# A change to a kernel

A Trainium2 kernel in Tile. Each change is traced through the code before it is run; then its result is given, and at the end why.

## The inputs

The reference program's inputs, by name, type and shape:

~~~text
x: float32 [16, 1024, 256]
adj: int32 [16, 1024, 1024]
L0_gnn_Wq: float32 [256, 256]
L0_gnn_bq: float32 [256]
L0_gnn_Wk: float32 [256, 256]
L0_gnn_bk: float32 [256]
L0_gnn_Wv: float32 [256, 256]
L0_gnn_bv: float32 [256]
L0_gnn_Wo: float32 [256, 256]
L0_gnn_bo: float32 [256]
L1_gnn_a_0: float32 [256, 1]
L1_gnn_a_1: float32 [256, 1]
L1_gnn_a_2: float32 [256, 1]
L1_gnn_a_3: float32 [256, 1]
~~~

## The kernel

This version passes the check below.

~~~python
from contextlib import ExitStack
import concourse.bass as bass
import concourse.tile as tile
from concourse import mybir
from concourse.masks import make_identity
from concourse._compat import with_exitstack
F32 = mybir.dt.float32
F32R = mybir.dt.float32r
BF16 = mybir.dt.bfloat16
I32 = mybir.dt.int32
U16 = mybir.dt.uint16
AF = mybir.ActivationFunctionType
ALU = mybir.AluOpType
AX = mybir.AxisListType
P = 128
HEADS = 8
HD = 32
GROUP = 4
N_KINDS = 4
EPS = 1e-5
SLOPE = 0.2
NEG_INF = -9000000000000000.0
MASKED = -1e30
KIND = 1
FLOOR = 1e28
@with_exitstack
def gnn_kernel(
    ctx: ExitStack,
    tc: tile.TileContext,
    x: bass.AP,
    adj: bass.AP,
    wq: bass.AP,
    bq: bass.AP,
    wk: bass.AP,
    bk: bass.AP,
    wv: bass.AP,
    bv: bass.AP,
    wo: bass.AP,
    bo: bass.AP,
    a_0: bass.AP,
    a_1: bass.AP,
    a_2: bass.AP,
    a_3: bass.AP,
    out: bass.AP,
):
    nc = tc.nc
    B, N, D = x.shape
    NT = N // P
    NC = D // P
    SCALE = HD ** (-0.5)
    HALF = 512
    LAG = NT + 1
    LEAD = NT + 1
    const = ctx.enter_context(tc.tile_pool(name="const", bufs=1))
    graph = ctx.enter_context(tc.tile_pool(name="graph", bufs=2))
    keys = ctx.enter_context(tc.tile_pool(name="keys", bufs=1))
    work = ctx.enter_context(tc.tile_pool(name="work", bufs=2))
    ptp = ctx.enter_context(tc.tile_pool(name="ptp", bufs=5))
    dram = ctx.enter_context(tc.tile_pool(name="dram", bufs=2, space=bass.MemoryType.DRAM))
    small = ctx.enter_context(tc.tile_pool(name="small", bufs=4))
    ps_s = ctx.enter_context(tc.tile_pool(name="ps_s", bufs=1, space=bass.MemoryType.PSUM))
    ps_e = ctx.enter_context(tc.tile_pool(name="ps_e", bufs=1, space=bass.MemoryType.PSUM))
    ps_tr = ctx.enter_context(tc.tile_pool(name="ps_tr", bufs=2, space=bass.MemoryType.PSUM))
    ps_acc = ctx.enter_context(tc.tile_pool(name="ps_acc", bufs=2, space=bass.MemoryType.PSUM))
    ident = const.tile([P, P], F32, name="ident")
    make_identity(nc, ident)
    bq_t = const.tile([P, NC], F32, name="bq_t")
    bk_t = const.tile([P, NC], F32, name="bk_t")
    a_t = const.tile([P, NC, N_KINDS], F32, name="a_t")
    with nc.allow_non_contiguous_dma(reason="a few hundred elements, once"):
        nc.sync.dma_start(out=bq_t, in_=bq.rearrange("(c p) -> p c", p=P))
        nc.sync.dma_start(out=bk_t, in_=bk.rearrange("(c p) -> p c", p=P))
        for k, a in enumerate((a_0, a_1, a_2, a_3)):
            nc.sync.dma_start(out=a_t[:, :, k], in_=a.rearrange("(c p) o -> p (c o)", p=P))
    bv_t = const.tile([P, D], F32, name="bv_t")
    bo_t = const.tile([P, D], F32, name="bo_t")
    nc.sync.dma_start(out=bv_t, in_=bv.partition_broadcast(P))
    nc.sync.dma_start(out=bo_t, in_=bo.partition_broadcast(P))
    def transposed_weight(w, name):
        rows = work.tile([P, NC, D], F32, tag="p", name=f"{name}_rows", bufs=4)
        nc.sync.dma_start(out=rows, in_=w.rearrange("(c p) f -> p c f", p=P))
        wt = const.tile([P, NC, D], F32, name=name)
        tr = ps_tr.tile([P, 4, P], F32, tag="tr", name=f"{name}_tr")
        for fc in range(NC):
            for oc in range(NC):
                nc.tensor.transpose(tr[:, fc * NC + oc, :], rows[:, oc, fc * P : (fc + 1) * P], ident)
        nc.vector.tensor_copy(wt.rearrange("p c f -> p (c f)"), tr.rearrange("p c f -> p (c f)"))
        return wt
    wqT = transposed_weight(wq, "wqT")
    wkT = transposed_weight(wk, "wkT")
    wvT = transposed_weight(wv, "wvT")
    woT = transposed_weight(wo, "woT")
    def norm_of(mv, n, tag):
        g = nc.gpsimd
        shape = [P, n]
        ve = small.tile(shape, F32, tag=f"ve{tag}")
        g.tensor_scalar(ve, mv[:, :, 1], EPS, None, ALU.add)
        half = small.tile(shape, F32, tag=f"half{tag}")
        g.tensor_scalar(half, ve, -0.5, None, ALU.mult)
        first = small.tile(shape, I32, tag=f"first{tag}")
        g.tensor_scalar(first, ve.bitcast(I32), -0.5, float(0x5F3759DF), ALU.mult, ALU.add)
        r = small.tile(shape, F32, tag=f"r{tag}")
        g.tensor_copy(r, first.bitcast(F32))
        for _ in range(3):
            sq = small.tile(shape, F32, tag=f"sq{tag}")
            g.tensor_tensor(sq, r, r, ALU.mult)
            g.tensor_tensor(sq, sq, half, ALU.mult)
            g.tensor_scalar(sq, sq, 1.5, None, ALU.add)
            g.tensor_tensor(r, r, sq, ALU.mult)
        shift = small.tile(shape, F32, tag=f"shift{tag}")
        g.tensor_tensor(shift, mv[:, :, 0], r, ALU.mult)
        g.tensor_scalar(shift, shift, -1.0, None, ALU.mult)
        return r, shift
    def stats_of(xt, mv):
        st = small.tile([P, nc.vector.BN_STATS_DIM], F32, tag="bnst")
        nc.vector.bn_stats(out=st, in_=xt)
        nc.vector.bn_aggr(out=mv, in_=st)
    qds, kds, vs, keysets = {}, {}, {}, {}
    class Piece:
        def __init__(self, b, first, n=1):
            self.b, self.first, self.n = b, first, n
            self.cols = slice(first * P, (first + n) * P)
            self.tags = ("xin", "h0", "hT", "hi", "lo") if n == 1 else ("adj", "p", "qt", "p", "p")
        def buffer(self, i, shape, dtype=F32, bufs=2):
            tag = self.tags[i]
            return work.tile(shape, dtype, tag=tag, name=tag, bufs=4 if tag == "p" else bufs)
        def load(self):
            self.x = self.buffer(0, [P, self.n, D])
            nc.sync.dma_start(
                out=self.x, in_=x[self.b, self.cols, :].rearrange("(t p) d -> p t d", p=P)
            )
        def stats(self):
            mv = small.tile([P, self.n, nc.vector.BN_AGGR_DIM], F32, tag=f"mv0{self.n}")
            for t in range(self.n):
                stats_of(self.x[:, t, :], mv[:, t, :])
            self.norm = norm_of(mv, self.n, f"0{self.n}")
        def normed(self):
            r, shift = self.norm
            self.h = self.buffer(1, [P, self.n, D])
            for t in range(self.n):
                nc.scalar.activation(
                    self.h[:, t, :], self.x[:, t, :], AF.Relu,
                    bias=shift[:, t : t + 1], scale=r[:, t : t + 1],
                )
        def turn(self):
            self.hT = self.buffer(2, [P, NC, self.n * P])
            for c in range(NC):
                if c == 0 or self.n > 1:
                    tr = ps_acc.tile([P, NC if self.n == 1 else self.n, P], F32, tag="acc", name="trn0")
                for t in range(self.n):
                    nc.tensor.transpose(
                        tr[:, c if self.n == 1 else t, :], self.h[:, t, c * P : (c + 1) * P], ident
                    )
                if self.n > 1:
                    nc.scalar.copy(self.hT[:, c, :], tr.rearrange("p t n -> p (t n)"))
            if self.n == 1:
                nc.scalar.copy(self.hT, tr)
        def project(self, which, oc):
            wT, bias = ((wkT, bk_t), (wqT, bq_t))[which]
            b, w = self.b, self.n * P
            if b not in kds:
                kds[b] = dram.tile([NC, GROUP, 2, 2, HD, N], F32, tag="kd", name=f"kd_{b}")
            if b not in qds and which == 1:
                qds[b] = dram.tile([NC, GROUP, 2, HD, N], F32, tag="qd", name=f"qd_{b}")
            ps = ps_acc.tile([P, w], F32, tag="acc", name="proj")
            for fc in range(NC):
                nc.tensor.matmul(
                    ps,
                    lhsT=wT[:, fc, oc * P : (oc + 1) * P],
                    rhs=self.hT[:, fc, :],
                    start=(fc == 0),
                    stop=(fc == NC - 1),
                )
            hi = self.buffer(3, [P, w], F32R, 4)
            lo = self.buffer(4, [P, w], F32R, 4)
            nc.scalar.activation(hi, ps, AF.Identity, bias=bias[:, oc : oc + 1])
            nc.vector.scalar_tensor_tensor(
                lo, ps, bias[:, oc : oc + 1], hi.bitcast(F32), ALU.add, ALU.subtract
            )
            for part, src in enumerate((hi, lo)):
                rows = src.bitcast(F32)
                if which == 0:
                    for twice in range(2):
                        nc.sync.dma_start(out=kds[b][oc, :, part, twice, :, self.cols], in_=rows)
                else:
                    nc.sync.dma_start(out=qds[b][oc, :, part, :, self.cols], in_=rows)
        def values(self):
            b = self.b
            if b not in vs:
                vs[b] = graph.tile([P, NT, D], F32, tag="v", name=f"v_{b}")
            for t in range(self.n):
                ps = ps_acc.tile([P, D], F32, tag="acc", name="vproj")
                for fc in range(NC):
                    nc.tensor.matmul(
                        ps,
                        lhsT=self.hT[:, fc, t * P : (t + 1) * P],
                        rhs=wvT[:, fc, :],
                        start=(fc == 0),
                        stop=(fc == NC - 1),
                    )
                nc.vector.tensor_tensor(vs[b][:, self.first + t, :], ps, bv_t, ALU.add)
    def load_key(b, h):
        kt = keys.tile([P, N], F32R, tag=f"k{h}", name=f"k{h}_{b}")
        nc.sync.dma_start(
            out=kt.bitcast(F32),
            in_=kds[b][h // GROUP, h % GROUP].rearrange("l w d n -> (l w d) n"),
        )
        keysets.setdefault(b, {})[h] = kt
    h1s, h1Ts, x1ds = {}, {}, {}
    kinds_seen = const.tile([P, B * NT], F32, name="kinds_seen")
    class Attend:
        def __init__(self, b, t):
            self.b, self.t = b, t
            self.rows = slice(t * P, (t + 1) * P)
            self.probs, self.turned = {}, {}
        def load_queries(self):
            self.qt = work.tile([P, HEADS, P], F32R, tag="qt")
            for twice in range(2):
                nc.sync.dma_start(
                    out=self.qt[twice * 2 * HD : (twice + 1) * 2 * HD].bitcast(F32),
                    in_=qds[self.b].rearrange("c r l d n -> (l d) (c r) n")[:, :, self.rows],
                )
        def load(self):
            self.adj = work.tile([P, N], I32, tag="adj")
            nc.sync.dma_start(out=self.adj, in_=adj[self.b, self.rows, :])
            self.xb = work.tile([P, D], F32, tag="xb")
            nc.sync.dma_start(out=self.xb, in_=x[self.b, self.rows, :])
        def mask(self):
            code = work.tile([P, N], BF16, tag="code0", bufs=1)
            nc.gpsimd.tensor_scalar(code, self.adj, 5.0, -1.0, ALU.min, ALU.max)
            nc.gpsimd.tensor_tensor(self.xb, self.xb, bo_t, ALU.add)
            self.code = code
        def flag(self):
            return kinds_seen[:, self.b * NT + self.t : self.b * NT + self.t + 1]
        def mask_scores(self):
            code = self.code
            nc.vector.tensor_reduce(self.flag(), code, AX.X, ALU.max)
            self.neg = work.tile([P, N], BF16, tag="neg")
            nc.vector.tensor_scalar(self.neg, code, 0.0, MASKED, ALU.is_equal, ALU.mult)
            self.sums = small.tile([P, HEADS], F32, tag="sums")
            self.oT = work.tile([P, NC, P], F32, tag="oT")
        def scores(self, h):
            self.ps = ps_s.tile([P, N], F32, tag="s", name="s")
            for nh in range(N // HALF):
                cols = slice(nh * HALF, (nh + 1) * HALF)
                nc.tensor.matmul(
                    self.ps[:, cols],
                    lhsT=self.qt[:, h, :],
                    rhs=keysets[self.b][h][:, cols],
                    start=True,
                    stop=True,
                )
        def softmax_max(self, h):
            p = work.tile([P, N], F32, tag="p", bufs=4)
            self.nmx = small.tile([P, 1], F32, tag="nmx")
            nc.vector.tensor_tensor_reduce(
                out=p, in0=self.ps, in1=self.neg, scale=-SCALE, scalar=FLOOR,
                op0=ALU.add, op1=ALU.min, accum_out=self.nmx,
            )
            self.probs[h] = p
        def softmax_exp(self, h):
            p = self.probs[h]
            nc.scalar.activation(
                p, p, AF.Exp, bias=self.nmx, scale=-1.0, accum_out=self.sums[:, h : h + 1]
            )
        def turn(self, h, half):
            if half == 0:
                self.turned[h] = ptp.tile([P, NT, P], F32, tag="pT", name="pT")
            turn_half(self.probs[h], self.turned[h], half)
        def reciprocals(self, g):
            rec = small.tile([P, GROUP], F32, tag="rec")
            nc.vector.tensor_scalar(rec, self.sums[:, g * GROUP : (g + 1) * GROUP], 1e-30, None, ALU.max)
            nc.vector.reciprocal(rec, rec)
            self.wide = work.tile([P, GROUP, HD], F32, tag="wide", bufs=1)
            nc.vector.tensor_copy(self.wide, rec.unsqueeze(2).to_broadcast([P, GROUP, HD]))
        def turn_reciprocals(self):
            wide = self.wide
            tr = ps_acc.tile([P, P], F32, tag="acc", name="trr")
            nc.tensor.transpose(tr, wide.rearrange("p g d -> p (g d)"), ident)
            self.recT = work.tile([P, P], F32, tag="recT", bufs=1)
            nc.scalar.copy(self.recT, tr)
        def combine(self, g):
            heads = range(g * GROUP, (g + 1) * GROUP)
            self.o = ps_acc.tile([P, P], F32, tag="acc", name="o")
            for j in range(NT):
                for h in heads:
                    r = slice((h % GROUP) * HD, (h % GROUP + 1) * HD)
                    nc.tensor.matmul(
                        self.o[r, :],
                        lhsT=vs[self.b][:, j, h * HD : (h + 1) * HD],
                        rhs=self.turned[h][:, j, :],
                        start=(j == 0),
                        stop=(j == NT - 1),
                    )
        def combined(self, g):
            nc.vector.tensor_tensor(self.oT[:, g, :], self.o, self.recT, ALU.mult)
        def output(self):
            self.y = ps_acc.tile([P, D], F32, tag="acc", name="y")
            for g in range(NC):
                nc.tensor.matmul(
                    self.y, lhsT=self.oT[:, g, :], rhs=woT[:, g, :], start=(g == 0), stop=(g == NC - 1)
                )
        def residual(self):
            if self.t == 0:
                h1s[self.b] = graph.tile([P, NT, D], F32, tag="h1", name=f"h1_{self.b}")
                h1Ts[self.b] = graph.tile([P, NC, N], F32, tag="h1T", name=f"h1T_{self.b}")
            self.x1 = work.tile([P, D], F32, tag="x1")
            nc.vector.tensor_tensor(self.x1, self.y, self.xb, ALU.add)
            mv = small.tile([P, 1, nc.vector.BN_AGGR_DIM], F32, tag="mv1")
            stats_of(self.x1, mv[:, 0, :])
            self.norm = norm_of(mv, 1, "1")
            if self.t == 0:
                x1ds[self.b] = dram.tile([N, D], F32, tag=f"x1d{self.b}", name=f"x1d_{self.b}", bufs=1)
            nc.sync.dma_start(out=x1ds[self.b][self.rows, :], in_=self.x1)
        def normed(self):
            r, shift = self.norm
            nc.scalar.activation(
                h1s[self.b][:, self.t, :], self.x1, AF.Relu, bias=shift[:, 0:1], scale=r[:, 0:1]
            )
        def turn_normed(self):
            tr = ps_acc.tile([P, NC, P], F32, tag="acc", name="trn")
            for c in range(NC):
                nc.tensor.transpose(tr[:, c, :], h1s[self.b][:, self.t, c * P : (c + 1) * P], ident)
            nc.scalar.copy(h1Ts[self.b][:, :, self.rows], tr)
    def turn_half(p, pT, half, copy=nc.scalar.copy):
        tr = ps_tr.tile([P, 4, P], F32, tag="tr", name="trp")
        for j in range(4):
            jj = half * 4 + j
            nc.tensor.transpose(tr[:, j, :], p[:, jj * P : (jj + 1) * P], ident)
        copy(pT[:, half * 4 : half * 4 + 4, :], tr)
    class Edges:
        def __init__(self, b, t):
            self.b, self.t = b, t
            self.rows = slice(t * P, (t + 1) * P)
        def load(self):
            self.adj = work.tile([P, N], I32, tag="adj")
            nc.sync.dma_start(out=self.adj, in_=adj[self.b, self.rows, :])
        def prepare(self):
            self.code = work.tile([P, N], BF16, tag="code1", bufs=1)
            nc.gpsimd.tensor_scalar(self.code, self.adj, 5.0, 0.0, ALU.min, ALU.max)
            self.ha = work.tile([P, NC, P], F32, tag="ha")
            for c in range(NC):
                nc.gpsimd.tensor_scalar(
                    self.ha[:, c], h1Ts[self.b][:, c, self.rows], a_t[:, c, 0:1], 0.0, ALU.mult, ALU.add
                )
        def mask(self):
            self.neg = work.tile([P, N], BF16, tag="neg1", bufs=1)
            nc.vector.tensor_scalar(self.neg, self.code, float(KIND), MASKED, ALU.not_equal, ALU.mult)
        def score(self, nh):
            cols = slice(nh * HALF, (nh + 1) * HALF)
            if nh == 0:
                self.e = ps_e.tile([P, N], F32, tag="e", name="e")
            for c in range(NC):
                nc.tensor.matmul(
                    self.e[:, cols],
                    lhsT=self.ha[:, c, :],
                    rhs=h1Ts[self.b][:, c, cols],
                    start=(c == 0),
                    stop=(c == NC - 1),
                )
        def softmax_max(self):
            self.sel = work.tile([P, N], F32, tag="sel", bufs=1)
            top = small.tile([P, 1], F32, tag="top")
            nc.vector.tensor_tensor_reduce(
                out=self.sel, in0=self.e, in1=self.neg, scale=-1.0, scalar=3e38,
                op0=ALU.add, op1=ALU.min, accum_out=top,
            )
            self.nmx = small.tile([P, 1], F32, tag="nmx1")
            nc.vector.scalar_tensor_tensor(self.nmx, top, SLOPE, top, ALU.mult, ALU.min)
            nc.vector.scalar_tensor_tensor(self.sel, self.sel, SLOPE, self.sel, ALU.mult, ALU.min)
        def softmax_exp(self):
            self.total = small.tile([P, 1], F32, tag="total")
            nc.scalar.activation(
                self.sel, self.sel, AF.Exp, bias=self.nmx, scale=-1.0, accum_out=self.total
            )
            self.x1 = work.tile([P, D], F32, tag="x1b")
            nc.sync.dma_start(out=self.x1, in_=x1ds[self.b][self.rows, :])
        def turn(self, half):
            if half == 0:
                self.pT = ptp.tile([P, NT, P], F32, tag="pT1", name="pT1", bufs=1)
            turn_half(self.sel, self.pT, half, nc.vector.tensor_copy)
        def gather(self, half):
            if half == 0:
                self.o = ps_e.tile([P, D], F32, tag="e", name="o1")
            for j in range(half * NT // 2, (half + 1) * NT // 2):
                nc.tensor.matmul(
                    self.o, lhsT=self.pT[:, j, :], rhs=h1s[self.b][:, j, :],
                    start=(j == 0), stop=(j == NT - 1),
                )
        def store(self):
            rec = small.tile([P, 1], F32, tag="rec1")
            nc.vector.reciprocal(rec, self.total)
            ot = work.tile([P, D], F32, tag="ot")
            nc.vector.scalar_tensor_tensor(ot, self.o, rec, self.x1, ALU.mult, ALU.add)
            nc.sync.dma_start(out=out[self.b, self.rows, :], in_=ot)
    def layer_1_of_kinds(b):
        h1 = graph.tile([P, NT, D], F32, tag="h1", name=f"h1g_{b}")
        h1T = graph.tile([P, NC, N], F32, tag="h1T", name=f"h1Tg_{b}")
        for t in range(NT):
            rows = slice(t * P, (t + 1) * P)
            xt = work.tile([P, D], F32, tag="x1")
            nc.sync.dma_start(out=xt, in_=x1ds[b][rows, :])
            mv = small.tile([P, 1, nc.vector.BN_AGGR_DIM], F32, tag="mv1")
            stats_of(xt, mv[:, 0, :])
            r, shift = norm_of(mv, 1, "1")
            nc.scalar.activation(h1[:, t, :], xt, AF.Relu, bias=shift[:, 0:1], scale=r[:, 0:1])
            tr = ps_acc.tile([P, NC, P], F32, tag="acc", name="trn")
            for c in range(NC):
                nc.tensor.transpose(tr[:, c, :], h1[:, t, c * P : (c + 1) * P], ident)
            nc.scalar.copy(h1T[:, :, rows], tr)
        for t in range(NT):
            rows = slice(t * P, (t + 1) * P)
            at = work.tile([P, N], I32, tag="adj")
            nc.sync.dma_start(out=at, in_=adj[b, rows, :])
            xt = work.tile([P, D], F32, tag="x1b")
            nc.sync.dma_start(out=xt, in_=x1ds[b][rows, :])
            code = work.tile([P, N], BF16, tag="code1", bufs=1)
            nc.gpsimd.tensor_scalar(code, at, 5.0, 0.0, ALU.min, ALU.max)
            sel = work.tile([P, N], F32, tag="sel", bufs=1)
            nc.vector.memset(sel, NEG_INF)
            for k in range(N_KINDS):
                ha = work.tile([P, NC, P], F32, tag="ha")
                for c in range(NC):
                    nc.gpsimd.tensor_scalar(
                        ha[:, c], h1T[:, c, rows], a_t[:, c, k : k + 1], 0.0, ALU.mult, ALU.add
                    )
                is_k = work.tile([P, N], U16, tag="neg")
                nc.vector.tensor_scalar(is_k, code, float(k + 1), None, ALU.is_equal)
                e = ps_e.tile([P, N], F32, tag="e", name="eg")
                for nh in range(N // HALF):
                    cols = slice(nh * HALF, (nh + 1) * HALF)
                    for c in range(NC):
                        nc.tensor.matmul(
                            e[:, cols], lhsT=ha[:, c, :], rhs=h1T[:, c, cols],
                            start=(c == 0), stop=(c == NC - 1),
                        )
                nc.vector.copy_predicated(sel, is_k, e)
            nc.vector.scalar_tensor_tensor(sel, sel, SLOPE, sel, ALU.mult, ALU.max)
            nmx = small.tile([P, 1], F32, tag="nmx1")
            nc.vector.tensor_reduce(nmx, sel, AX.X, ALU.max, negate=True)
            total = small.tile([P, 1], F32, tag="total")
            nc.scalar.activation(sel, sel, AF.Exp, bias=nmx, scale=1.0, accum_out=total)
            pT = ptp.tile([P, NT, P], F32, tag="pT1", name="pT1g", bufs=1)
            for half in range(2):
                turn_half(sel, pT, half)
            o = ps_acc.tile([P, D], F32, tag="acc", name="og")
            for j in range(NT):
                nc.tensor.matmul(o, lhsT=pT[:, j, :], rhs=h1[:, j, :], start=(j == 0), stop=(j == NT - 1))
            rec = small.tile([P, 1], F32, tag="rec1")
            nc.vector.reciprocal(rec, total)
            ot = work.tile([P, D], F32, tag="ot")
            nc.vector.scalar_tensor_tensor(ot, o, rec, xt, ALU.mult, ALU.add)
            nc.sync.dma_start(out=out[b, rows, :], in_=ot)
    def attend_of(s):
        return Attend(*divmod(s, NT)) if 0 <= s < B * NT else None
    def edges_of(s):
        s -= LAG
        return Edges(*divmod(s, NT)) if 0 <= s < B * NT else None
    def piece_of(s):
        s += LEAD
        return Piece(*divmod(s, NT)) if s < B * NT else None
    with tc.manual_schedule():
        first = [Piece(0, 0, 4), Piece(0, 4, 4), Piece(1, 0)]
        for piece in first:
            piece.load()
        for piece in first:
            piece.stats()
            piece.normed()
        for piece in first:
            piece.turn()
            for which in range(2):
                for oc in range(NC):
                    piece.project(which, oc)
            piece.values()
        now, edge, piece = attend_of(0), None, piece_of(0)
        now.load_queries()
        for h in range(HEADS):
            load_key(0, h)
        now.load()
        now.mask()
        now.mask_scores()
        piece.load()
        was, piece_was = None, None
        for s in range(B * NT + LAG):
            b, t = divmod(s, NT)
            nxt, edge_nxt, piece_nxt = attend_of(s + 1), edges_of(s + 1), piece_of(s + 1)
            for h in range(HEADS):
                turning, th = (now, h - 2) if h >= 2 else (was, HEADS + h - 2)
                if now:
                    now.scores(h)
                    if t == NT - 1 and b + 1 < B:
                        load_key(b + 1, h)
                if h == 1 and was:
                    was.reciprocals(1)
                if h == 3 and was:
                    was.combined(1)
                if h == 5 and now:
                    now.reciprocals(0)
                if h == 7 and now:
                    now.combined(0)
                if now:
                    now.softmax_max(h)
                if turning:
                    turning.turn(th, 0)
                if h < 2 and edge:
                    edge.score(h)
                if h == 2 and was:
                    was.turn_reciprocals()
                if h == 3 and was:
                    was.output()
                if h == 4 and edge:
                    edge.turn(0)
                if h == 5 and edge:
                    edge.gather(0)
                if h == 6 and now:
                    now.turn_reciprocals()
                if h == 7 and edge:
                    edge.gather(1)
                if turning:
                    turning.turn(th, 1)
                if now:
                    now.softmax_exp(h)
                if h < 2 and piece_was:
                    piece_was.project(1, h)
                if h == 2 and was:
                    was.combine(1)
                if h == 3 and piece_was:
                    piece_was.values()
                if h == 4 and edge:
                    edge.turn(1)
                if h == 4 and piece:
                    piece.turn()
                if h == 5 and piece:
                    piece.project(0, 0)
                if h == 6 and now:
                    now.combine(0)
                if h == 7 and was:
                    was.turn_normed()
                if h == 7 and piece:
                    piece.project(0, 1)
                if h == 0 and piece:
                    piece.stats()
                if h == 2 and edge:
                    edge.softmax_max()
                if h == 2 and piece:
                    piece.normed()
                if h == 3 and edge:
                    edge.softmax_exp()
                if h == 3 and was:
                    was.residual()
                if h == 6 and was:
                    was.normed()
                if h == 7 and edge:
                    edge.store()
                if h == 1:
                    if edge_nxt:
                        edge_nxt.load()
                    if nxt:
                        nxt.load()
                if h == 2:
                    if piece_nxt:
                        piece_nxt.load()
                    if edge_nxt:
                        edge_nxt.prepare()
                if h == 4:
                    if edge_nxt:
                        edge_nxt.mask()
                    if nxt:
                        nxt.mask()
                if h == 5 and nxt:
                    nxt.load_queries()
                if h == 6 and nxt:
                    nxt.mask_scores()
            was, now = now, nxt
            edge = edge_nxt
            piece_was, piece = piece, piece_nxt
        seen = small.tile([P, B], F32, tag="seen", bufs=1)
        nc.vector.tensor_reduce(seen, kinds_seen.rearrange("p (b t) -> p b t", t=NT), AX.X, ALU.max)
        seen_d = dram.tile([P, B], F32, tag="seen_d", name="seen_d", bufs=1)
        nc.sync.dma_start(out=seen_d, in_=seen)
        row = small.tile([1, P, B], F32, tag="row", bufs=1)
        nc.sync.dma_start(out=row, in_=seen_d.rearrange("p b -> (p b)").unsqueeze(0))
        top = small.tile([1, B + 1], F32, tag="tops", bufs=1)
        nc.vector.tensor_reduce(top[:, :B], row.rearrange("o p b -> o b p"), AX.X, ALU.max)
        nc.vector.tensor_reduce(top[:, B : B + 1], top[:, :B], AX.X, ALU.max)
        other = small.tile([1, B + 1], I32, tag="other", bufs=1)
        nc.vector.tensor_scalar(other, top, KIND + 0.5, None, ALU.is_gt)
    def found(i):
        return nc.values_load(
            other[0:1, i : i + 1], min_val=0, max_val=1,
            skip_runtime_bounds_check_because="the result of a comparison is 0 or 1",
        )
    with tc.If(found(B) > 0):
        for b in range(B):
            with tc.If(found(b) > 0):
                layer_1_of_kinds(b)
_INS = [
    "x", "adj",
    "L0_gnn_Wq", "L0_gnn_bq", "L0_gnn_Wk", "L0_gnn_bk", "L0_gnn_Wv", "L0_gnn_bv", "L0_gnn_Wo", "L0_gnn_bo",
    "L1_gnn_a_0", "L1_gnn_a_1", "L1_gnn_a_2", "L1_gnn_a_3",
]
def kernel(**inputs):
    import numpy as np
    import concourse.bacc as bacc
    from concourse.bass_utils import run_bass_kernel_spmd
    nc = bacc.Bacc("TRN2", target_bir_lowering=False, num_devices=1)
    arrays, args = {}, []
    for name in _INS:
        a = np.ascontiguousarray(inputs[name])
        arrays[f"in_{name}"] = a
        args.append(nc.dram_tensor(f"in_{name}", a.shape, mybir.dt.from_np(a.dtype), kind="ExternalInput").ap())
    shape = inputs["x"].shape
    args.append(nc.dram_tensor("out_0", shape, F32, kind="ExternalOutput").ap())
    with tile.TileContext(nc) as tc:
        gnn_kernel(tc, *args)
    r = run_bass_kernel_spmd(nc, [arrays], core_ids=[0])
    return r.results[0]["out_0"]
~~~

## The check

Each version is built for the chip and then run in the instruction-level simulator with its race detector on. The run must end, and the outputs must be finite and agree with the reference within bounds. A version can fail by a data race, a semaphore race, a deadlock, NaN or inf, wrong values, a read of memory that it has not written, or a refusal by the build. The simulator fills memory that was never written with NaN and refuses most reads of bytes that still belong to an earlier tile. Tile gives a tile its slot at its first write; tiles of one tag take their slots in the order in which the code first writes them, while other ready work may be reordered; a deadlock over slots is found when the kernel is built.

## Change 1, to the kernel above

~~~diff
--- before.py
+++ after.py
@@ -120,9 +120,11 @@
         def __init__(self, b, first, n=1):
             self.b, self.first, self.n = b, first, n
             self.cols = slice(first * P, (first + n) * P)
-            self.tags = ("xin", "h0", "hT", "hi", "lo") if n == 1 else ("adj", "p", "qt", "p", "p")
+            self.tags = ("xin", "h0", "hT", "hi", "lo") if n == 1 else ("adj", "pT", "qt", "p", "p")
         def buffer(self, i, shape, dtype=F32, bufs=2):
             tag = self.tags[i]
+            if tag == "pT":
+                return ptp.tile(shape, dtype, tag=tag, name=tag)
             return work.tile(shape, dtype, tag=tag, name=tag, bufs=4 if tag == "p" else bufs)
         def load(self):
             self.x = self.buffer(0, [P, self.n, D])
@@ -172,24 +174,30 @@
                     stop=(fc == NC - 1),
                 )
             hi = self.buffer(3, [P, w], F32R, 4)
+            nc.scalar.activation(hi, ps, AF.Identity, bias=bias[:, oc : oc + 1])
+            self.projected = (which, oc, ps, bias, hi)
+        def split(self):
+            which, oc, ps, bias, hi = self.projected
+            b, w = self.b, self.n * P
             lo = self.buffer(4, [P, w], F32R, 4)
-            nc.scalar.activation(hi, ps, AF.Identity, bias=bias[:, oc : oc + 1])
             nc.vector.scalar_tensor_tensor(
                 lo, ps, bias[:, oc : oc + 1], hi.bitcast(F32), ALU.add, ALU.subtract
             )
             for part, src in enumerate((hi, lo)):
                 rows = src.bitcast(F32)
+                queue = nc.scalar if self.n > 1 and part == 1 else nc.sync
                 if which == 0:
                     for twice in range(2):
-                        nc.sync.dma_start(out=kds[b][oc, :, part, twice, :, self.cols], in_=rows)
+                        queue.dma_start(out=kds[b][oc, :, part, twice, :, self.cols], in_=rows)
                 else:
-                    nc.sync.dma_start(out=qds[b][oc, :, part, :, self.cols], in_=rows)
+                    queue.dma_start(out=qds[b][oc, :, part, :, self.cols], in_=rows)
         def values(self):
             b = self.b
             if b not in vs:
                 vs[b] = graph.tile([P, NT, D], F32, tag="v", name=f"v_{b}")
             for t in range(self.n):
                 ps = ps_acc.tile([P, D], F32, tag="acc", name="vproj")
+                self.vproj = ps
                 for fc in range(NC):
                     nc.tensor.matmul(
                         ps,
@@ -198,7 +206,10 @@
                         start=(fc == 0),
                         stop=(fc == NC - 1),
                     )
-                nc.vector.tensor_tensor(vs[b][:, self.first + t, :], ps, bv_t, ALU.add)
+                if self.n > 1:
+                    self.biased(t)
+        def biased(self, t=0):
+            nc.vector.tensor_tensor(vs[self.b][:, self.first + t, :], self.vproj, bv_t, ALU.add)
     def load_key(b, h):
         kt = keys.tile([P, N], F32R, tag=f"k{h}", name=f"k{h}_{b}")
         nc.sync.dma_start(
@@ -252,21 +263,19 @@
                 )
         def softmax_max(self, h):
             p = work.tile([P, N], F32, tag="p", bufs=4)
-            self.nmx = small.tile([P, 1], F32, tag="nmx")
+            nmx = small.tile([P, 1], F32, tag="nmx")
             nc.vector.tensor_tensor_reduce(
                 out=p, in0=self.ps, in1=self.neg, scale=-SCALE, scalar=FLOOR,
-                op0=ALU.add, op1=ALU.min, accum_out=self.nmx,
+                op0=ALU.add, op1=ALU.min, accum_out=nmx,
             )
-            self.probs[h] = p
+            self.probs[h] = (p, nmx)
         def softmax_exp(self, h):
-            p = self.probs[h]
-            nc.scalar.activation(
-                p, p, AF.Exp, bias=self.nmx, scale=-1.0, accum_out=self.sums[:, h : h + 1]
-            )
+            p, nmx = self.probs[h]
+            nc.scalar.activation(p, p, AF.Exp, bias=nmx, scale=-1.0, accum_out=self.sums[:, h : h + 1])
         def turn(self, h, half):
             if half == 0:
                 self.turned[h] = ptp.tile([P, NT, P], F32, tag="pT", name="pT")
-            turn_half(self.probs[h], self.turned[h], half)
+            turn_half(self.probs[h][0], self.turned[h], half)
         def reciprocals(self, g):
             rec = small.tile([P, GROUP], F32, tag="rec")
             nc.vector.tensor_scalar(rec, self.sums[:, g * GROUP : (g + 1) * GROUP], 1e-30, None, ALU.max)
@@ -460,18 +469,20 @@
         s += LEAD
         return Piece(*divmod(s, NT)) if s < B * NT else None
     with tc.manual_schedule():
-        first = [Piece(0, 0, 4), Piece(0, 4, 4), Piece(1, 0)]
-        for piece in first:
+        first = [Piece(0, 0, 4), Piece(0, 4, 4)]
+        piece_was = Piece(1, 0)
+        for piece in (*first, piece_was):
             piece.load()
-        for piece in first:
+        for piece in (*first, piece_was):
             piece.stats()
             piece.normed()
         for piece in first:
             piece.turn()
+        for piece in first:
             for which in range(2):
                 for oc in range(NC):
                     piece.project(which, oc)
-            piece.values()
+                    piece.split()
         now, edge, piece = attend_of(0), None, piece_of(0)
         now.load_queries()
         for h in range(HEADS):
@@ -480,16 +491,31 @@
         now.mask()
         now.mask_scores()
         piece.load()
-        was, piece_was = None, None
+        for early in first:
+            early.values()
+        piece_was.turn()
+        for oc in range(NC):
+            piece_was.project(0, oc)
+            piece_was.split()
+        was = None
         for s in range(B * NT + LAG):
             b, t = divmod(s, NT)
             nxt, edge_nxt, piece_nxt = attend_of(s + 1), edges_of(s + 1), piece_of(s + 1)
             for h in range(HEADS):
+                ending, eh = (now, h - 1) if h >= 1 else (was, HEADS - 1)
                 turning, th = (now, h - 2) if h >= 2 else (was, HEADS + h - 2)
                 if now:
                     now.scores(h)
                     if t == NT - 1 and b + 1 < B:
                         load_key(b + 1, h)
+                if h == 0 and piece_was and s > 0:
+                    piece_was.split()
+                if h in (1, 2) and piece_was:
+                    piece_was.split()
+                if h == 4 and piece_was:
+                    piece_was.biased()
+                if h == 6 and piece:
+                    piece.split()
                 if h == 1 and was:
                     was.reciprocals(1)
                 if h == 3 and was:
@@ -500,6 +526,8 @@
                     now.combined(0)
                 if now:
                     now.softmax_max(h)
+                if ending:
+                    ending.softmax_exp(eh)
                 if turning:
                     turning.turn(th, 0)
                 if h < 2 and edge:
@@ -518,8 +546,6 @@
                     edge.gather(1)
                 if turning:
                     turning.turn(th, 1)
-                if now:
-                    now.softmax_exp(h)
                 if h < 2 and piece_was:
                     piece_was.project(1, h)
                 if h == 2 and was:
~~~

### Trace

1. The hunks in order.
 - `Piece.tags`: for n=4, `h0` moves from tag "p" (work) to "pT" (ptp, 5 slots). hT stays on "qt".
 - `project` keeps the matmul and `hi`; the new `split` makes `lo` and the DRAM stores. For n=4, `lo` goes out on the scalar queue.
 - `values`/`biased`: for n=1 the bias add becomes a separate call.
 - `softmax_max`/`softmax_exp`: `nmx` is kept per head in `probs`.
 - Prologue: Piece(1,0) becomes `piece_was`. Both large pieces turn first, then project and split. `early.values()` moves behind `load_queries`, `load_key`, `load`, `mask` and `mask_scores`.
 - Loop: adds `split` at h=0,1,2,6, `biased` at h=4, and `softmax_exp` one head later.

2. Shapes. HEADS*HD = 256, so D=256 and NC=2. `turn_half` covers 8 blocks, so NT=8 and N=1024. The large `h0` is [128,4,256] F32, 4096 B per partition. The pT tile [128,8,128] F32 is also 4096 B. No slot grows. Two `h0` tiles are live out of five slots, and both end with `turn()`. Closed.

3. Does `probs` as a tuple reach every reader? `turn` uses `self.probs[h][0]`, and `softmax_exp` unpacks `p, nmx`. Tag "nmx" has 4 slots with two live. Closed.

4. Late exp. At h=1 `ending` is (now, 0). At h=2 exp(1) runs, then turn(0). At the next s, h=0 gives (was, 7), then turn of head 6. `reciprocals(0)` at h=5 reads sums 0..3, and exp(3) ran at h=4. `reciprocals(1)` at h=1 of the next step reads sums 4..7, and exp(7) ran at h=0. Tag "p" holds heads h, h-1 and h-2, three of four slots. At s=128 (B=16) `now` is None and `was` still supplies head 7. Closed.

5. Is each `projected` consumed before it is overwritten? At s=0, `piece_was` = Piece(1,0) has already split (0,0) and (0,1), and `s > 0` skips h=0. Then project(1,0) at h=0 is split at h=1, and project(1,1) at h=1 is split at h=2. For `piece`, project(0,0) at h=5 is split at h=6. Project(0,1) at h=7 is split by `piece_was` at the next h=0. Each one is paired.

6. Could the keys of batch 1 be loaded before they are stored? Piece 15 is `piece` at s=6. Its oc=0 keys are stored at s=6, h=6. Its oc=1 keys are stored at s=7, h=0, after `load_key(1, 0)` is written. That load reads `kds[b][0, 0]`, i.e. oc=0 only. The first load with oc=1 is h=4. Queries oc=0 and oc=1 are stored at s=7, h=1 and h=2, and `nxt.load_queries()` comes at h=5. Closed.

7. "acc" slots (2) in the loop. h=2: the held projection is split first, then trr is taken and copied out, then o. h=3: `combined(1)` releases o, then y and vproj are live, two. y goes in `residual` at h=3, vproj in `biased` at h=4 before `piece.turn()`. h=7: `combined(0)` frees o, then trn (copied) and the projection. The order of calls never needs a third slot. Closed.

8. The two DMA queues for hi and lo. SP and ACT both issue plain copies, which is legal HWDGE use. The stores write different `part` indices of one DRAM tile, and the key loads depend on both. Tile tracks those accesses. No transpose or cast is involved. Closed.

9. Now the moved `values`. It reads `lhsT=self.hT[:, fc, t * P : (t + 1) * P]`. For n=4, hT comes from `self.buffer(2, ...)` with tag "qt" and `bufs=2`:
 - Piece(0,0).hT takes qt slot 0, written in `turn()`.
 - Piece(0,4).hT takes qt slot 1, written in `turn()`.
 - `self.qt = work.tile([P, HEADS, P], F32R, tag="qt")` in `now.load_queries()` is the third tile.
 Before the change both `values()` calls preceded `load_queries`, so both slots could drain. Now `for early in first: early.values()` stands after it. Can slot 0 be released without `values`? No: a tile's release depends on all its accessors, and the four values blocks of Piece(0,0) read this hT.

10. Is that only a delay, since PE could run `values` while the SP queue waits? With each engine in the written order:
 - SP: the qt DMAs stand ahead of the key loads and ahead of `nc.sync.dma_start(out=self.adj, ...)` of `now.load()`.
 - GpSimd: `mask` needs adj.
 - DVE: `nc.vector.tensor_reduce(self.flag(), code, AX.X, ALU.max)` in `mask_scores` needs code, and stands ahead of every add of `values`.
 - PE: vproj t=0 and t=1 take the two "acc" slots. t=2 needs t=0's slot, which `self.biased(t)` on DVE frees.
 The Trainium skill's PSUM page says the VectorE queue is strict FIFO, so an add placed behind the reduce cannot overtake it.

11. The ring: qt DMA waits for hT slot 0; slot 0 waits for the t=3 matmuls; t=2 and t=3 wait for the adds on DVE; the adds wait behind `mask_scores`; that waits for `mask`; that waits for the adj DMA; that sits behind the qt DMA on SP. It closes. A scheduler that allocates strictly in written order stops even sooner, at the third "qt" tile.

12. Could reordering break the ring? If the adds were hoisted above `mask_scores`, or the adj load above the qt load, `values` would finish and slot 0 would free. Other ready work may be reordered in general, but this block is under `with tc.manual_schedule():`, whose body is not printed. The loop's sizes fit the written order exactly. At h=6, heads 0..3 await `combine(0)` while turn(4) takes the fifth pT slot. At h=2, heads 4..7 plus the new head 0 again make five. That supports, without proving, that written order is kept.

13. The other late prologue pieces. `piece_was.turn()` uses tag "hT" with its own two slots, and its "h0" and "xin" tiles have two slots for Piece(1,0) and Piece(1,1). Nothing more is found there.

14. Weighing. The loop changes hold in index, slot and order. The one fault is the third "qt" tile, first written before the last readers of the first. In written order it is a certain slot cycle, found at build before any data exists. The remaining doubt is whether manual scheduling still reorders. The forecast is a deadlock over the "qt" slots.

Verdict before the run: it deadlocks (chance of passing: 19 in 100).

### Result

The version deadlocked.

~~~text
DeadlockException: Deadlock detected!
Tile qt_378 (needed by I-379, InstDMACopy from kernel.py::230) is waiting for a slot of tag 'qt' (without tag= or offset=, a tile's tag is its name) of pool 'work' (bufs=2); all of that tag's slots are held by qt_270, qt_283.
Tile vproj_420 (needed by I-421, InstMatmult from kernel.py::202) is waiting for a slot of tag 'acc' of pool 'ps_acc' (bufs=2); all of that tag's slots are held by vproj_412, vproj_416.
If the tiles on a line above must be live at the same time, raise bufs= for their tag or give some of them another tag.
  line 640, in kernel: with tile.TileContext(nc) as tc:
~~~

## Trying a fix

Steps 9 to 11 found this fault. qt_270 and qt_283 are the two large pieces' hT tiles, and qt_378 is the tile of now.load_queries(). vproj_420 is the t=2 block of step 10, behind vproj_412 and vproj_416. The late values need other slots for hT.

~~~diff
--- before.py
+++ after.py
@@ -121,5 +121,5 @@
             self.b, self.first, self.n = b, first, n
             self.cols = slice(first * P, (first + n) * P)
-            self.tags = ("xin", "h0", "hT", "hi", "lo") if n == 1 else ("adj", "pT", "qt", "p", "p")
+            self.tags = ("xin", "h0", "hT", "hi", "lo") if n == 1 else ("adj", "pT", "pT", "p", "p")
         def buffer(self, i, shape, dtype=F32, bufs=2):
             tag = self.tags[i]
~~~

Queries then find a free "qt" slot, so the adj load, mask_scores and the adds can follow. Two h0 and two hT tiles, each 4096 B, fill four of five pT slots; head 0 takes the fifth and head 1 the first h0's slot, already released by turn(). The late values free the other two. No pool grows. The remaining risk is a second fault in the loop, where recounting the acc, p and pT slots finds none. Chance of passing: 88 in 100.

The patched version passed the check.

The pass confirms that the patch, one line and so tested alone, cures the fault for the check; the patched version was not run on a chip. The late `values` calls stay. It gives up spare "pT" slots: two of the first five turned heads must reuse the slots that `hT` held. A third "qt" slot (`bufs=3` at each "qt" tile) is another place, at 4096 B more per partition; no run tested it.

## Why change 1 failed

The deciding rule: a tile waits at its first write while all slots of its tag are held, and a release needs all accessors of the old tile; with each engine in the written order, this deadlocks when the release sits, through the waiting engines, behind that write. The original kernel was protected by calling `piece.values()` inside the loop over `first`, so the last readers of both `hT` tiles stood before `now.load_queries()`.

On a chip. The build stops while the instructions are being ordered, so no program exists and nothing reaches a chip.

The trace in hindsight. The forecast of a deadlock was right, and steps 9 to 11 decided it. The adds behind `mask_scores` are not in the message; the code supplies them.

Step 12 rested on the unprinted body of `tc.manual_schedule()`, inferring kept order from the pT counts. The result settles that doubt as far as it matters: no reordering opened the ring. Step 11's aside about stopping "even sooner" was conditional. The message lists the third vproj as waiting too, so the matmul stream had come that far. The closures in steps 4 to 8 and 13 concern code that the patched version shares, and the same check accepts it. Step 2's count of "pT" tiles rises there from two to four of five in the prologue.

To carry over. When calls are moved later in a manually scheduled kernel, list the tiles they read last and check whether another tile of the same tag, under whatever name, is first written in between and finds no free slot. Then follow each waiting engine's written order to see whether the release sits behind that write.
